# A change to a kernel

A Trainium2 kernel in Tile. Each change is traced through the code before it is run; then its result is given, and at the end why.

## The inputs

From the reference program:

~~~python
kernel_name = 'mk_recurrent_d1_jaxref_r2_9a3359'
_drawn_inputs = setup_inputs
def setup_inputs(seed: int=0):
    np.random.seed(seed)
    _w = jnp.asarray
    def _L0_attn_setup():
        import jax, jax.numpy as jnp
        import numpy as np
        D_MODEL = 512
        N_HEADS = 16
        D_K = D_MODEL // N_HEADS
        WINDOW = 256
        NEG_INF = -1e+30
        key = jax.random.key(seed)
        ks = jax.random.split(key, 9)
        d = D_MODEL
        scale = 0.02
        return {'x': jax.random.normal(ks[0], (1, 1024, d), dtype=jnp.float32), 'Wq': jax.random.normal(ks[1], (d, d), dtype=jnp.float32) * scale, 'bq': jax.random.normal(ks[2], (d,), dtype=jnp.float32) * scale, 'Wk': jax.random.normal(ks[3], (d, d), dtype=jnp.float32) * scale, 'bk': jax.random.normal(ks[4], (d,), dtype=jnp.float32) * scale, 'Wv': jax.random.normal(ks[5], (d, d), dtype=jnp.float32) * scale, 'bv': jax.random.normal(ks[6], (d,), dtype=jnp.float32) * scale, 'Wo': jax.random.normal(ks[7], (d, d), dtype=jnp.float32) * scale, 'bo': jax.random.normal(ks[8], (d,), dtype=jnp.float32) * scale}
    _L0_attn_in = _L0_attn_setup()
    def _L0_ffn_setup():
        import jax, jax.numpy as jnp
        import numpy as np
        MAX_VAL = 100.0
        key = jax.random.key(seed)
        k1, k2, k3 = jax.random.split(key, 3)
        B, S, D_IN, D_OUT = (4, 4096, 512, 512)
        x = jax.random.normal(k1, (B, S, D_IN), dtype=jnp.float32)
        weights = jax.random.normal(k2, (D_OUT, D_IN), dtype=jnp.float32)
        scale = jnp.ones((D_OUT,), dtype=jnp.float32)
        bias = jax.random.normal(k3, (D_OUT,), dtype=jnp.float32)
        return {'x': x, 'weights': weights, 'scale': scale, 'bias': bias}
    _L0_ffn_in = _L0_ffn_setup()
    _d = {'L0_attn_x': _L0_attn_in['x'], 'L0_attn_Wq': _L0_attn_in['Wq'], 'L0_attn_bq': _L0_attn_in['bq'], 'L0_attn_Wk': _L0_attn_in['Wk'], 'L0_attn_bk': _L0_attn_in['bk'], 'L0_attn_Wv': _L0_attn_in['Wv'], 'L0_attn_bv': _L0_attn_in['bv'], 'L0_attn_Wo': _L0_attn_in['Wo'], 'L0_attn_bo': _L0_attn_in['bo'], 'L0_ffn_weights': _L0_ffn_in['weights'], 'L0_ffn_scale': _L0_ffn_in['scale'], 'L0_ffn_bias': _L0_ffn_in['bias']}
    _x0 = _d['L0_attn_x']
    _d['L0_attn_x'] = jax.random.normal(jax.random.fold_in(jax.random.key(seed), 1), (8, 1024, 512), dtype=_x0.dtype)
    del _x0
    return _d
def setup_inputs(seed=0):
    import zlib
    import numpy as np
    out = dict(_drawn_inputs(seed))
    spreads = {'L0_ffn_scale': (1.0, 0.2)}
    factors = {'L0_attn_bq': 22.212, 'L0_attn_bk': 64.0, 'L0_ffn_bias': 3.253}
    for name, (base, spread) in spreads.items():
        noise = np.random.default_rng([zlib.crc32(name.encode()), seed]).standard_normal(out[name].shape)
        drawn = base * np.exp(spread * noise) if base else spread * noise
        out[name] = jnp.asarray(drawn.astype(out[name].dtype))
    for name, factor in factors.items():
        out[name] = (out[name] * factor).astype(out[name].dtype)
    return out
~~~

## The kernel

This version passes the check below.

~~~python
import math
from contextlib import ExitStack
import concourse.bass as bass
import concourse.tile as tile
from concourse import mybir
from concourse.masks import make_identity
from concourse._compat import with_exitstack
F32 = mybir.dt.float32
F32R = mybir.dt.float32r
BF16 = mybir.dt.bfloat16
AF = mybir.ActivationFunctionType
ALU = mybir.AluOpType
AX = mybir.AxisListType
P = 128
B = 8
L = 1024
D = 512
H = 16
DK = D // H
WINDOW = 256
NT = L // P
NC = D // P
NH = P // DK
HALF = 512
EPS = 1e-5
MAX_VAL = 100.0
MASKED = -1e30
LOWEST = -3.0e38
SCALE = 1.0 / math.sqrt(DK)
NW = L // WINDOW
MT = P // NW
assert MT == 32 and DK == 32 and NW == 4
S_QUADS = [
    [(4, 0, 512)],
    [(5, 0, 512)],
    [(6, 0, 512)],
    [(7, 0, 512)],
    [(7, 512, 1024)],
    [(4, 512, 640), (6, 512, 896)],
    [(5, 512, 768), (1, 0, 256)],
    [(3, 0, 512)],
    [(0, 0, 128), (2, 0, 384)],
]
T_QUADS = [
    [(1, 0, 0)],
    [(1, 1, 0)],
    [(1, 2, 0)],
    [(1, 3, 0)],
    [(1, 4, 0)],
    [(1, 5, 128), (1, 7, 384)],
    [(1, 6, 256), (0, 2, 256)],
    [(0, 0, 0)],
    [(0, 1, 128), (0, 3, 384)],
]
NQ = len(T_QUADS)
assert NQ == len(S_QUADS)
FIRST = {1: 0, 0: 6}
LAST = {1: 6, 0: 8}
TOTAL = {1: 0, 0: 7}
@with_exitstack
def tile_gated_window_attention(
    ctx: ExitStack,
    tc: tile.TileContext,
    x: bass.AP,
    wq: bass.AP,
    bq: bass.AP,
    wk: bass.AP,
    bk: bass.AP,
    wv: bass.AP,
    bv: bass.AP,
    wo: bass.AP,
    bo: bass.AP,
    fw: bass.AP,
    fscale: bass.AP,
    fbias: bass.AP,
    out: bass.AP,
):
    nc = tc.nc
    PSUM = bass.MemoryType.PSUM
    def pool(name, bufs, **kw):
        return ctx.enter_context(tc.tile_pool(name=name, bufs=bufs, **kw))
    const = pool("const", 1)
    xpool = pool("xpool", 5)
    xres = pool("xres", 3)
    seq = pool("seq", 2)
    vpool = pool("vpool", 12)
    qk = pool("qk", 3)
    heads = pool("heads", 6)
    probs = pool("probs", 2)
    total = pool("total", 1)
    tmp = pool("tmp", 5)
    parts = pool("parts", 1)
    rows_p = pool("rows", 1)
    small = pool("small", 4)
    spill = pool("spill", 2, space=bass.MemoryType.DRAM)
    ps_q = pool("ps_q", 1, space=PSUM)
    ps_a = pool("ps_a", 2, space=PSUM)
    ps_t = pool("ps_t", 2, space=PSUM)
    ctx.enter_context(tc.manual_schedule())
    def head_rows(h):
        return slice(h * DK, (h + 1) * DK)
    def bank(name, dtype=F32, n=512):
        return ps_t.tile([P, n], dtype, tag="bank", name=name)
    def temp(name):
        return tmp.tile([P, D], F32, tag="tmp", name=name)
    def tokens(a, b, it):
        return a[b].rearrange("(w m) d -> m w d", w=NW)[it * MT : (it + 1) * MT]
    xt = {}
    def load_x(b, it, queue=nc.sync):
        where, tag = (vpool, "v") if (b, it // 4) == (0, 1) else (xpool, "x")
        t = where.tile([P, D], F32, tag=tag, name=f"x_{b}_{it}")
        queue.dma_start(t, tokens(x, b, it))
        xt[b, it] = t
    staged = {}
    def fetch_weight(name, src, tiles, queues):
        staged[name] = [t[:, o, :] for t in tiles for o in range(t.shape[1])]
        n = D // len(tiles)
        for i, t in enumerate(tiles):
            queues[i % len(queues)].dma_start(t, src[i * n : (i + 1) * n, :].rearrange("(o p) d -> p o d", p=P))
    def chunks(where, tag, name):
        t = where.tile([P, NC, D], F32, tag=tag, name=name)
        return [t[:, 0:2, :], t[:, 2:4, :]]
    for it in range(4):
        load_x(0, it, (nc.sync, nc.scalar)[it % 2])
        if it == 1:
            fetch_weight("wk", wk, chunks(probs, "p", "wk_st"), [nc.sync, nc.scalar])
    bias_r = temp("bias_r")[0 : 3 * NC, 0:P]
    for i, src in enumerate((bq, bk, bv)):
        nc.sync.dma_start(bias_r[i * NC : (i + 1) * NC, :], src.rearrange("(c p) -> c p", p=P))
    bias_c = const.tile([P, 3 * NC], F32, name="bias_c")
    bq_c, bk_c, bv_c = (bias_c[:, i * NC : (i + 1) * NC] for i in range(3))
    for it in range(4, NT):
        load_x(0, it)
    fetch_weight("wq", wq, chunks(probs, "p", "wq_st"), [nc.sync])
    fetch_weight("wv", wv, chunks(total, "total1", "wv_st"), [nc.sync])
    fetch_weight("fw", fw, chunks(total, "total0", "fw_st"), [nc.sync])
    rows = {}
    for name, src in (("fscale", fscale), ("fbias", fbias), ("bo", bo)):
        t = const.tile([P, D], F32, name=f"{name}_r")
        nc.sync.dma_start(t, src.partition_broadcast(P))
        rows[name] = t
    fetch_weight(
        "wo", wo,
        [heads.tile([P, 1, D], F32, tag="a0", name=f"wo_st_{o}") for o in range(NC)], [nc.sync],
    )
    ident = const.tile([P, P], F32, name="ident")
    make_identity(nc, ident)
    identb = const.tile([P, P], BF16, name="identb")
    neg_half = const.tile([P, 4], F32, name="neg_half")
    nc.gpsimd.memset(neg_half, -0.5)
    ones = const.tile([P, DK], F32, name="ones")
    nc.gpsimd.memset(ones, 1.0)
    neg1 = const.tile([P, P], BF16, name="neg1")
    nc.gpsimd.memset(neg1, -1.0)
    after = const.tile([P, P], BF16, name="after")
    place_of = const.tile([P, P], BF16, name="place_of")
    stage = temp("stage")[:, 0:P]
    nc.gpsimd.memset(after, 0.0)
    nc.gpsimd.memset(stage, 0.0)
    for h in range(NH):
        own = after[h * MT : (h + 1) * MT, :].rearrange("r (m w) -> r m w", w=NW)
        nc.gpsimd.affine_select(
            out=own, in_=own, compare_op=ALU.is_ge, fill=MASKED, base=0,
            pattern=[[-1, MT], [0, NW]], channel_multiplier=1,
        )
    def more_constants():
        nc.vector.tensor_copy(identb, ident)
        for h in range(NH):
            own = slice(h * MT, (h + 1) * MT)
            nc.vector.tensor_copy(
                stage[own, :].rearrange("r (m w) -> r m w", w=NW),
                ident[own, own].unsqueeze(2).to_broadcast([MT, MT, NW]),
            )
        nc.vector.tensor_copy(place_of, stage)
    class Work:
        def __init__(
            self, cost, run, split=None, edge=False, late=False, ready=None, turn=False,
            opens=False, closes=False, slow=False,
        ):
            self.cost, self.run, self.split = cost, run, split
            self.edge, self.late, self.turn = edge or turn, late, turn
            self.opens, self.closes, self.slow = opens, closes, closes and slow
            self.ready = ready or (lambda: True)
            self.early = False
    wT, turned = {}, set()
    copies = [0]
    def evacuate(dst, src):
        copies[0] += 1
        if copies[0] % 2:
            nc.vector.tensor_copy(dst, src)
        else:
            nc.scalar.copy(dst, src)
    def turn_weight(name):
        def turn(c):
            if c == 0:
                wT[name] = const.tile(
                    [P, NC, D], F32R if name == "fw" else F32, name=f"{name}T"
                )
            dst = wT[name]
            if name == "wk":
                if c == 0:
                    staged["quad"] = ps_q.tile([P, NH, 512], F32, tag="quad", name="wkT")
                ps = staged["quad"][:, c, :]
            else:
                ps = bank(f"{name}T_{c}")
            for o in range(NC):
                nc.tensor.transpose(
                    ps[:, o * P : (o + 1) * P], staged[name][o][:, c * P : (c + 1) * P], ident
                )
            if name == "fw":
                sg = temp(f"sign_{c}")
                nc.vector.tensor_scalar(sg, ps, 0.0, 2.0, ALU.is_ge, ALU.mult)
                nc.vector.tensor_scalar(dst[:, c, :], sg, -1.0, None, ALU.add)
            elif name == "wo":
                nc.scalar.mul(dst[:, c, :], ps, 0.5)
                turned.add(("wo", c))
            elif name == "wk":
                staged["copy", c] = lambda: (
                    nc.vector.tensor_copy(dst[:, c, :], ps) if c % 2
                    else nc.scalar.copy(dst[:, c, :], ps)
                )
            else:
                evacuate(dst[:, c, :], ps)
        return [lambda c=c: turn(c) for c in range(NC)]
    xnT, scaled, normed = {}, set(), set()
    def norm_work(b, half):
        its = range(4 * half, 4 * half + 4)
        mv, rstd, shift_by = {}, {}, {}
        def stats(i, it):
            if i == 0:
                mv[0] = small.tile([P, 4, 2], F32, tag="mv", name=f"mv_{b}_{half}")
            st = small.tile([P, 6], F32, tag="st", name=f"st_{b}_{it}")
            nc.vector.bn_stats(st, xt[b, it])
            nc.vector.bn_aggr(mv[0][:, i, :], st)
        def scale(lo=0, hi=4):
            if lo == 0:
                rstd[0] = small.tile([P, 4], F32, tag="rstd", name=f"rstd_{b}_{half}")
            r = rstd[0][:, lo:hi]
            nc.gpsimd.tensor_scalar(r, mv[0][:, lo:hi, 1], EPS, None, ALU.add)
            nc.gpsimd.tensor_tensor(r, r, neg_half[:, lo:hi], ALU.pow)
            if b == 0:
                return
            shift_by[0] = small.tile([P, 4], F32, tag="nmr", name=f"nmr_{b}_{half}")
            scaled.add((b, half))
            nc.gpsimd.tensor_tensor(shift_by[0], mv[0][:, :, 0], rstd[0], ALU.mult)
            nc.gpsimd.tensor_scalar(shift_by[0], shift_by[0], -1.0, None, ALU.mult)
        def normalise(i, it):
            x = xt[b, it]
            normed.add((b, it))
            if b == 0:
                nc.vector.tensor_scalar(
                    x, x, mv[0][:, i, 0:1], rstd[0][:, i : i + 1], ALU.subtract, ALU.mult
                )
                return
            nc.scalar.activation(
                x, x, AF.Identity, bias=shift_by[0][:, i : i + 1], scale=rstd[0][:, i : i + 1]
            )
        def turn(i, it):
            if (b, half) not in xnT:
                xnT[b, half] = seq.tile([P, NC, HALF], F32, tag="xnT", name=f"xnT_{b}_{half}")
            turned.add((b, it))
            ps = bank(f"xnT_ps_{b}_{it}")
            x = xt.pop((b, it))
            normed.discard((b, it))
            for c in range(NC):
                nc.tensor.transpose(ps[:, c * P : (c + 1) * P], x[:, c * P : (c + 1) * P], ident)
            nc.scalar.copy(
                xnT[b, half][:, :, i * P : (i + 1) * P], ps.rearrange("p (c t) -> p c t", c=NC)
            )
        return (
            [lambda i=i, it=it: stats(i, it) for i, it in enumerate(its)],
            scale,
            [lambda i=i, it=it: normalise(i, it) for i, it in enumerate(its)],
            [lambda i=i, it=it: turn(i, it) for i, it in enumerate(its)],
        )
    def xn_cols(b, it):
        return xnT[b, it // 4][:, :, (it % 4) * P : (it % 4 + 1) * P]
    vt, qt, kt, gd = {}, {}, {}, {}
    def product(name, pairs, cost, after, ready=None, slow=False):
        hold = []
        n = len(pairs)
        def chunk(i, lo=0, hi=512):
            if i == 0 and lo == 0:
                hold.append(bank(name))
            lhsT, rhs = pairs[i]()
            for q in range(NH):
                cols = head_rows(q)
                nc.tensor.matmul(
                    hold[0][cols, lo:hi], lhsT=lhsT[:, cols], rhs=rhs[:, lo:hi],
                    start=(i == 0 and lo == 0), stop=(i == n - 1), skip_group_check=True,
                )
            if i == n - 1 and hi == 512:
                after(hold[0])
        def work(i):
            def piece(lo, hi, split=None):
                return Work(
                    (hi - lo) / 512 * cost, lambda: chunk(i, lo, hi), split, ready=ready,
                    opens=i == 0 and lo == 0, closes=i == n - 1 and hi == 512, slow=slow,
                )
            def split(part):
                at = min(max(64 * math.ceil(part / cost * 8 - 0.3), 192), 320)
                return [piece(0, at), piece(at, 512)]
            return piece(0, 512, split)
        return [work(i) for i in range(n)]
    def values_work(b, it):
        def after(ps):
            vt[b, it] = vpool.tile([P, D], F32, tag="v", name=f"v_{b}_{it}")
            nc.scalar.copy(vt[b, it], ps)
        return product(
            f"v_ps_{b}_{it}",
            [(lambda c=c: (xn_cols(b, it)[:, c, :], wT["wv"][:, c, :])) for c in range(NC)],
            0.86,
            after,
            lambda: (b, it) in turned,
        )
    def heads_work(b, g, half, which):
        w, bias, into = {"q": ("wq", bq_c, qt), "k": ("wk", bk_c, kt)}[which]
        def after(ps):
            if (b, g) not in into:
                into[b, g] = qk.tile([P, L], F32, tag=which, name=f"{which}_{b}_{g}")
            nc.scalar.activation(
                into[b, g][:, half * HALF : (half + 1) * HALF], ps, AF.Identity,
                bias=bias[:, g : g + 1], scale=1.0,
            )
        return product(
            f"{which}_ps_{b}_{g}_{half}",
            [
                (lambda c=c: (wT[w][:, c, g * P : (g + 1) * P], xnT[b, half][:, c, :]))
                for c in range(NC)
            ],
            0.86,
            after,
            lambda: all((b, half * 4 + i) in turned for i in range(4)),
        )
    def gate_work(b, it, plain=False):
        part, y, t = {}, {}, {}
        def split():
            src = xn_cols(b, it)
            for i in range(2):
                part[i] = parts.tile([P, NC, P], F32R, tag=f"x{i}", name=f"x{i}_{b}_{it}", bufs=2)
            nc.scalar.copy(part[0], src)
            nc.gpsimd.tensor_tensor(part[1], src, part[0].bitcast(F32), ALU.subtract)
        def after(ps):
            y[0] = temp(f"y_{b}_{it}")
            nc.vector.tensor_tensor(ps, ps, rows["fscale"], ALU.mult)
            nc.vector.tensor_tensor(y[0], ps, rows["fbias"], ALU.add)
            nc.gpsimd.tensor_scalar(y[0], y[0], MAX_VAL, -MAX_VAL, ALU.min, ALU.max)
        def squash():
            t[0] = temp(f"t_{b}_{it}")
            nc.scalar.activation(t[0], y[0], AF.Tanh, scale=0.5)
        def finish():
            nc.vector.scalar_tensor_tensor(t[0], t[0], 1.0, y[0], ALU.add, ALU.mult)
            if b not in gd:
                gd[b] = spill.tile([NT, P, D], F32, tag="g", name=f"g_{b}")
            nc.sync.dma_start(gd[b][it], t[0])
        squash = Work(0, squash, ready=lambda: 0 in y)
        finish = Work(0, finish, ready=lambda: 0 in t)
        hold = []
        def passes(i):
            if i == 0:
                hold.append(bank(f"y_ps_{b}_{it}"))
            for c in range(NC):
                nc.tensor.matmul(
                    hold[0], lhsT=part[i][:, c, :], rhs=wT["fw"][:, c, :],
                    start=(i == 0 and c == 0), stop=(i == 1 and c == NC - 1),
                )
            if i:
                after(hold[0])
        def both():
            passes(0)
            passes(1)
        if plain:
            main = product(
                f"y_ps_{b}_{it}",
                [(lambda c=c: (xn_cols(b, it)[:, c, :], wT["fw"].bitcast(F32)[:, c, :]))
                 for c in range(NC)],
                0.86,
                after,
                slow=True,
            )
            return None, main, squash, finish
        halves = [
            Work(1.0, lambda: passes(0), edge=True, ready=lambda: bool(part), opens=True),
            Work(1.0, lambda: passes(1), ready=lambda: bool(hold), closes=True, slow=True),
        ]
        main = Work(
            2.0, both, lambda _: halves, edge=True, ready=lambda: bool(part),
            opens=True, closes=True, slow=True,
        )
        split = Work(0, split, ready=lambda: (b, it) in turned)
        return split, [main], squash, finish
    mt = const.tile([P, NT, P], BF16, name="mt")
    nc.gpsimd.memset(mt, 0.0)
    pm = const.tile([P, 2, NT, NH], F32, name="pm")
    nc.gpsimd.memset(pm, LOWEST)
    shift = {}
    def quad(name):
        return ps_q.tile([P, NH, 512], F32, tag="quad", name=name)
    def maxima_quad(b, g, n):
        sc = quad(f"s_{b}_{g}_{n}")
        at, masked = 0, []
        for i, lo, hi in S_QUADS[n]:
            at += hi - lo
            if lo <= i * P < hi:
                masked.append(at // P - 1)
        if masked:
            step = max(masked[-1] - masked[0], 1)
            for h in range(NH):
                rows_h = after[head_rows(h), :].unsqueeze(1)
                nc.tensor.matmul(
                    sc[:, h, :].rearrange("p (a t) -> p a t", t=P)[:, masked[0] :: step, :],
                    lhsT=place_of[head_rows(h), :],
                    rhs=rows_h.to_broadcast([MT, len(masked), P]),
                    start=True,
                    stop=False,
                    skip_group_check=True,
                )
        at = 0
        for i, lo, hi in S_QUADS[n]:
            w = hi - lo
            for h in range(NH):
                nc.tensor.matmul(
                    sc[:, h, at : at + w],
                    lhsT=qt[b, g][head_rows(h), i * P : (i + 1) * P],
                    rhs=kt[b, g][head_rows(h), lo:hi],
                    start=(at == 0 and not masked),
                    stop=True,
                    skip_group_check=True,
                )
            at += w
        at = 0
        for i, lo, hi in S_QUADS[n]:
            w = hi - lo
            nc.vector.tensor_reduce(
                pm[:, 0 if lo == 0 else 1, i, :], sc[:, :, at : at + w], AX.X, ALU.max
            )
            at += w
    def shift_parts(half):
        its = slice(half * 4, half * 4 + 4)
        m = small.tile([P, 4, NH, 4], F32, tag="m", name="m", bufs=2)
        part = mt.rearrange("p i (h r) -> p i h r", h=NH)[:, its]
        both = pm.rearrange("p c i h -> p i h c")[:, its]
        def reduce(out, of, op=ALU.add, **kw):
            with nc.allow_low_precision(reason="parts of a maximum, together exact"):
                nc.vector.tensor_reduce(out, of, AX.X, op, **kw)
        reduce(m[:, :, :, 0], both, ALU.max)
        reduce(part[:, :, :, 0], both, ALU.max)
        reduce(m[:, :, :, 1], part[:, :, :, 0:1], negate=True)
        reduce(m[:, :, :, 2], m[:, :, :, 0:2])
        reduce(part[:, :, :, 1], m[:, :, :, 0:2])
        reduce(m[:, :, :, 3], part[:, :, :, 1:2], negate=True)
        reduce(part[:, :, :, 2], m[:, :, :, 2:4])
    def shift_rows(b, g, half):
        ps = bank(f"mT_ps_{b}_{g}_{half}")
        for i in range(4):
            for h in range(NH):
                nc.tensor.matmul(
                    ps[head_rows(h), i * P : (i + 1) * P],
                    lhsT=mt[:, half * 4 + i, head_rows(h)], rhs=identb,
                    start=(i == 0), stop=True, skip_group_check=True,
                )
        t = rows_p.tile([P, HALF], BF16, tag=f"shift{half}", name=f"shift_{b}_{g}_{half}")
        nc.scalar.copy(t, ps)
        shift[b, g, half] = t
    def segments(n):
        at, segs = 0, []
        for f, j, lo in T_QUADS[n]:
            segs.append((f, j, lo, HALF - lo, at))
            at += HALF - lo
        return segs, at
    pts = {}
    def probs_quad(b, g, n):
        segs, width = segments(n)
        sc = quad(f"t_{b}_{g}_{n}")
        for k, (f, j, lo, w, at) in enumerate(segs):
            for h in range(NH):
                r = slice(h * DK, h * DK + 3)
                nc.tensor.matmul(
                    sc[:, h, at : at + w],
                    lhsT=neg1[r, :],
                    rhs=shift[b, g, f][r, lo : lo + w],
                    start=(k == 0),
                    stop=False,
                    skip_group_check=True,
                )
        for f, j, lo, w, at in segs:
            if j * P >= f * HALF:
                for h in range(NH):
                    nc.tensor.matmul(
                        sc[:, h, at : at + P],
                        lhsT=after[head_rows(h), :],
                        rhs=place_of[head_rows(h), :],
                        start=False,
                        stop=False,
                        skip_group_check=True,
                    )
        for f, j, lo, w, at in segs:
            q0 = f * HALF + lo
            for h in range(NH):
                nc.tensor.matmul(
                    sc[:, h, at : at + w],
                    lhsT=kt[b, g][head_rows(h), j * P : (j + 1) * P],
                    rhs=qt[b, g][head_rows(h), q0 : q0 + w],
                    start=False,
                    stop=True,
                    skip_group_check=True,
                )
        into = [f for f in (0, 1) if TOTAL[f] == n]
        if into:
            pt = total.tile([P, NH, HALF], F32, tag=f"total{into[0]}", name=f"p_{b}_{g}_{n}")
        else:
            pt = probs.tile([P, NH, HALF], F32, tag="p", name=f"p_{b}_{g}_{n}")
        nc.scalar.activation(pt[:, :, :width], sc[:, :, :width], AF.Exp, scale=SCALE)
        pts[b, g, n] = pt
    av = {}
    aT = {}
    def attend_quad(b, g, n):
        segs, _ = segments(n)
        for k, (f, j, lo, w, at) in enumerate(segs):
            first = n == FIRST[f]
            if first:
                av[b, g, f] = ps_a.tile([P, HALF], F32, tag="av", name=f"av_{b}_{g}_{f}")
            for h in range(NH):
                nc.tensor.matmul(
                    av[b, g, f][head_rows(h), lo : lo + w],
                    lhsT=vt[b, j][:, g * P + h * DK : g * P + (h + 1) * DK],
                    rhs=pts[b, g, n][:, h, at : at + w],
                    start=first,
                    stop=(n == LAST[f] and all(s[0] != f for s in segs[k + 1 :])),
                    skip_group_check=True,
                )
    def add_probs(b, g, n, held=False):
        def add(f, m, lo, w, at):
            t, p = pts[b, g, TOTAL[f]], pts[b, g, m]
            n_at_once = max(HALF // w, 1)
            for h in range(0, NH, n_at_once):
                hs = slice(h, h + n_at_once)
                nc.gpsimd.tensor_tensor(
                    t[:, hs, lo : lo + w], t[:, hs, lo : lo + w], p[:, hs, at : at + w], ALU.add
                )
        for f, j, lo, w, at in segments(n)[0]:
            if n > TOTAL[f] and not held:
                add(f, n, lo, w, at)
        for f in (0, 1):
            if n == TOTAL[f] and held:
                for early in range(FIRST[f], n):
                    for f2, j, lo, w, at in segments(early)[0]:
                        if f2 == f:
                            add(f, early, lo, w, at)
    def keep_sum(b, g, f, ps):
        aT[b, g, f] = heads.tile([P, HALF], F32, tag=f"a{f}", name=f"aT_{b}_{g}_{f}")
        nc.scalar.copy(aT[b, g, f], ps)
    def sum_keys(b, g, f):
        ps = bank(f"sum_{b}_{g}_{f}")
        for h in range(NH):
            nc.tensor.matmul(
                ps[head_rows(h), :],
                lhsT=ones,
                rhs=pts[b, g, TOTAL[f]][:, h, :],
                start=True,
                stop=True,
                skip_group_check=True,
            )
        keep_sum(b, g, f, ps)
    sums = {}
    def sum_quad(b, g, n):
        segs, _ = segments(n)
        for k, (f, j, lo, w, at) in enumerate(segs):
            first = n == FIRST[f]
            last = n == LAST[f] and all(s[0] != f for s in segs[k + 1 :])
            if first:
                sums[f] = bank(f"sum_{b}_{g}_{f}")
            for h in range(NH):
                nc.tensor.matmul(
                    sums[f][head_rows(h), lo : lo + w],
                    lhsT=ones,
                    rhs=pts[b, g, n][:, h, at : at + w],
                    start=first,
                    stop=last,
                    skip_group_check=True,
                )
            if last:
                keep_sum(b, g, f, sums[f])
    def invert(b, g, f, part):
        r = aT[b, g, f][:, part * P : (part + 1) * P]
        nc.vector.reciprocal(r, r)
    def normalise_heads(b, g, f, part=None):
        cols = slice(0, HALF) if part is None else slice(part * P, (part + 1) * P)
        nc.vector.tensor_tensor(
            aT[b, g, f][:, cols], av[b, g, f][:, cols], aT[b, g, f][:, cols], ALU.mult
        )
    back = {}
    def output_work(b, it):
        def fetch():
            g = xres.tile([P, D], F32, tag="io", name=f"gb_{b}_{it}")
            nc.sync.dma_start(g, gd[b][it])
            where, tag = (xres, "io") if b + 1 < B else (xpool, "x")
            xr = where.tile([P, D], F32, tag=tag, name=f"xb_{b}_{it}")
            nc.sync.dma_start(xr, tokens(x, b, it))
            back[it] = g, xr
        def after(ps):
            gb, xr = back.pop(it)
            s = temp(f"s_{b}_{it}")
            nc.vector.tensor_tensor(ps, ps, rows["bo"], ALU.add)
            nc.vector.tensor_tensor(s, ps, gb, ALU.mult)
            nc.gpsimd.tensor_tensor(s, s, xr, ALU.add)
            nc.sync.dma_start(tokens(out, b, it), s)
        pairs = [
            (lambda g=g: (aT[b, g, it // 4][:, (it % 4) * P : (it % 4 + 1) * P], wT["wo"][:, g, :]))
            for g in range(NC)
        ]
        return fetch, product(f"o_ps_{b}_{it}", pairs, 0.86, after, lambda: it in back, True)
    def last_output(b, it):
        gb, xr = back.pop(it)
        s = temp(f"s_{b}_{it}")
        def ahead():
            nc.gpsimd.tensor_tensor(s, gb, rows["bo"], ALU.mult)
            nc.gpsimd.tensor_tensor(xr, xr, s, ALU.add)
        def rest():
            for part, queue in enumerate((nc.sync, nc.scalar)):
                at = slice(part * 256, part * 256 + 256)
                ps = bank(f"o_ps_{b}_{it}_{part}")
                for g in range(NC):
                    for h in range(NH):
                        cols = slice((it % 4) * P + h * DK, (it % 4) * P + (h + 1) * DK)
                        nc.tensor.matmul(
                            ps[head_rows(h), 0:256],
                            lhsT=aT[b, g, it // 4][:, cols],
                            rhs=wT["wo"][:, g, at],
                            start=(g == 0),
                            stop=(g == NC - 1),
                            skip_group_check=True,
                        )
                nc.vector.tensor_tensor(s[:, at], ps[:, 0:256], gb[:, at], ALU.mult)
                nc.vector.tensor_tensor(s[:, at], s[:, at], xr[:, at], ALU.add)
                queue.dma_start(tokens(out, b, it)[:, :, at], s[:, at])
        return ahead, rest
    def row_work():
        wide = []
        def spread():
            wide.append(temp("bvb").rearrange("p (c t) -> p c t", c=NC))
            nc.vector.tensor_copy(wide[0], bv_c.unsqueeze(2).to_broadcast([P, NC, P]))
        def after(ps):
            nc.vector.scalar_tensor_tensor(rows["bo"], rows["bo"], 0.5, ps, ALU.mult, ALU.add)
        return spread, product(
            "bo_ps", [(lambda c=c: (wide[0][:, c, :], wT["wo"][:, c, :])) for c in range(NC)], 0.86, after,
            lambda: bool(wide) and all(("wo", c) in turned for c in range(NC)), True,
        )
    STEADY = (
        "V4 G2 V5 q20 | V7 G3 V6 k20 q21 G4 k21",
        "O4 G5 O5 | q30 N0 k30 O6 q31 G6 k31 G7",
        "N1 O7 O0 | O1 k00' V0' q00' O2 O3 q01'",
        "k01' V1' | q11' G0' V2' k10' G1' V3' k11' q10'",
    )
    OPENING = (
        "V2 G0 V3 V4 G1 V5 V7 V6 G2 k20 q21 k21",
        "G3 q20 q30 N0 k30 | G4 q31 G5 k31 G6 V0'",
        "G7 N1 W0 V1' W1 | k00' W2 q00' W3 V2' V3' q01'",
        "k01' G0' | q11' k10' R G1' k11' q10'",
    )
    CLOSING = (
        "V4 V5 | q20 V7 V6 k20 q21 k21",
        "O4 O5 | q30 k30 O6 q31 O7 k31",
        "H2 O0 H3 O1 H4 O2 H5 O3 H6 H7 |",
        "-",
    )
    class Block:
        def __init__(self, at, main):
            self.at, self.main, self.head, self.tail = at, main, [], []
            self.early = False
        def work(self):
            def free(fns):
                return [fn if isinstance(fn, Work) else Work(0, fn) for fn in fns]
            works = free(self.head) + self.main + free(self.tail)
            for w in works:
                w.early = self.early
            return works
    blocks, links = [], []
    def link(i, fn, tail=False):
        links.append((i, fn, tail))
    def plan(b, g, text):
        for word in text.split():
            kind, number = word[0], word.strip("'")[1:]
            bb = b + word.count("'")
            i = len(blocks)
            if kind == "|":
                for block in blocks:
                    block.early = block.early or block.at == (b, g)
                continue
            if kind == "N":
                half = int(number)
                stats, scale, normalise, turn = norm_work(b + 1, half)
                for k in range(4):
                    done = lambda key=(b + 1, 4 * half + k): key in normed
                    there = lambda key=(b + 1, 4 * half + k): key in xt
                    link(
                        i - 5 + (2 + k // 2 if half else 0) + k // 2,
                        Work(0, stats[k], late=True, ready=there),
                    )
                    by = lambda key=(b + 1, half): key in scaled
                    link(i + half + max(1, k), Work(0, normalise[k], ready=by))
                    link(i + half + 2 + k, Work(0.5, turn[k], turn=True, ready=done))
                link(i - 2 + 2 * half, Work(0, scale, late=True, ready=there))
                continue
            if kind == "-":
                main = []
            elif kind in "qk":
                main = heads_work(bb, int(number[0]), int(number[1]), kind)
            elif kind == "V":
                main = values_work(bb, int(number))
            elif kind == "W":
                main = [Work(0.5, turn_weight("wo")[int(number)], turn=True)]
            elif kind == "R":
                spread, main = row_work()
                link(i - 3, spread)
            elif kind == "O":
                fetch, main = output_work(b - 1, int(number))
                link(i - 1, fetch)
            else:
                split, main, squash, finish = gate_work(bb, int(number), kind == "H")
                if split is not None:
                    link(i - 3, split)
                later = 1 if b in (0, B - 1) else 0
                link(i + 2 + later, squash)
                link(i + 3 + later, finish)
            blocks.append(Block((b, g), main))
    for b in range(B):
        for g in range(NC):
            n0 = len(blocks)
            plan(b, g, (OPENING if b == 0 else STEADY if b + 1 < B else CLOSING)[g])
            if b + 1 == B:
                continue
            if g == 0:
                for it in range(4):
                    link(n0 + 1 + it, lambda b=b, it=it: load_x(b + 1, it))
            elif g == 1:
                for k in range(4):
                    ready = lambda key=(b + 1, k - 1): key[1] < 0 or key in turned
                    fn = lambda b=b, it=4 + k: load_x(b + 1, it)
                    link(n0 + 5 + k, Work(0, fn, ready=ready), True)
    for i, fn, tail in links:
        block = blocks[min(max(i, 0), len(blocks) - 1)]
        if isinstance(fn, Work) and fn.cost:
            block.main.insert(len(block.main) - 1, fn)
        elif tail or i >= len(blocks):
            block.tail.append(fn)
        else:
            block.head.append(fn)
    def beside(b, g):
        return [work for block in blocks if block.at == (b, g) for work in block.work()]
    class Beside:
        def __init__(self, work, own):
            self.work = list(work)
            self.own = list(own)
        def share(self):
            even = (sum(w.cost for w in self.work) + sum(self.own)) / len(self.own)
            return even - self.own.pop(0)
        def closes_slowly(self, want):
            for w in self.work:
                want -= w.cost
                if w.slow or want < 0:
                    return w.slow and want > -0.1
            return False
        def turn_ahead(self):
            i = next((i for i, w in enumerate(self.work) if w.turn), None)
            if i is None or not self.work[i].ready():
                return 0
            cost = 0.0
            for w in self.work:
                cost += 0 if w.turn else w.cost
                if cost > 2.4:
                    return 0
                if w.cost and not w.ready():
                    w = self.work.pop(i)
                    w.run()
                    return w.cost
            return 0
        def fill(self, want, kept=None, early=False, turns=1):
            spent, edge, put_off = 0.0, [], []
            since, slow, next_open = 9.0, False, False
            while self.work:
                w = self.work[0]
                if early and not w.early:
                    break
                free = w.cost == 0
                if not (free or w.turn or w.ready()):
                    while edge:
                        edge.pop(0).run()
                if not w.ready() or w.turn and turns < 1:
                    if not (free or w.turn):
                        break
                    turns = 0 if w.turn else turns
                    put_off.append(self.work.pop(0))
                    continue
                if w.late:
                    behind.append(w)
                elif free and kept is not None:
                    kept.append(w)
                elif free or spent + w.cost <= want + 0.1:
                    if w.edge:
                        edge.append(w)
                    else:
                        w.run()
                elif spent > want - (0.3 if w.cost == 1 else 0.1):
                    break
                elif w.split:
                    self.work[0:1] = w.split(want - spent)
                    for part in self.work[:2]:
                        part.early = w.early
                    continue
                elif w.edge:
                    edge.append(w)
                else:
                    w.run()
                if w.opens:
                    next_open = since < 9
                since += w.cost
                if w.closes:
                    since, slow, next_open = 0.0, w.slow, False
                turns -= w.turn
                spent += w.cost
                self.work.pop(0)
            again = []
            for w in edge:
                if w.turn and next_open and (slow or since < 0.8):
                    again.append(w)
                else:
                    w.run()
            self.work[0:0] = again + put_off
            if again:
                spent -= sum(w.cost for w in again)
                spent += self.fill(want - spent, kept, early, 0)
            return spent
    behind = []
    sides = {}
    def side(b, g):
        if (b, g) not in sides:
            old = (b, g) != (0, 0)
            own = [0.35, 0, 0.86 * old, 0, 0, 0, 0, 0.35, 0.86]
            sides[b, g] = Beside(beside(b, g), own)
        return sides[b, g]
    norms = [norm_work(0, half) for half in range(2)]
    warm = ps_a.tile([P, 512], F32, tag="av", name="warm")
    def idle_turns(n):
        for _ in range(n):
            nc.tensor.transpose(warm[:, 0:P], ident, ident)
    idle_turns(36)
    stats, scale, normalise, turn = norms[0]
    key_turns, first_keys = turn_weight("wk"), heads_work(0, 0, 0, "k")
    first_keys = [w.split(0.43) for w in first_keys]
    stats[0]()
    stats[1]()
    scale(0, 2)
    for k in range(2):
        normalise[k]()
    for k in range(2):
        turn[k]()
    idle_turns(4)
    for c in range(NC):
        key_turns[c]()
    staged["copy", 0]()
    stats[2]()
    staged["copy", 2]()
    staged["copy", 1]()
    staged["copy", 3]()
    stats[3]()
    scale(2, 4)
    for k in range(2, 4):
        normalise[k]()
    for low, _ in first_keys:
        low.run()
    ps = ps_a.tile([P, 512], F32, tag="av", name="bias_ps")
    nc.tensor.transpose(ps[:, 0 : 3 * NC], bias_r, ident[0 : 3 * NC, 0 : 3 * NC])
    nc.scalar.copy(bias_c, ps[:, 0 : 3 * NC])
    idle_turns(6)
    for k in range(2, 4):
        turn[k]()
        idle_turns(4)
    for _, high in first_keys:
        high.run()
    more_constants()
    stats, scale = norms[1][:2]
    for k in range(0, 4, 2):
        stats[k]()
        stats[k + 1]()
        scale(k, k + 2)
    for fn in turn_weight("wq"):
        fn()
    for w in heads_work(0, 0, 0, "q"):
        w.run()
    for k in range(4):
        norms[1][2][k]()
        norms[1][3][k]()
    for w in heads_work(0, 0, 1, "q"):
        w.run()
    def woven(works, turns):
        turns = [Work(0.5, fn) for fn in turns]
        return works[:2] + turns[:1] + works[2:] + turns[1:]
    wv_turns, fw_turns = turn_weight("wv"), turn_weight("fw")
    start = heads_work(0, 0, 1, "k")
    start += woven(heads_work(0, 1, 1, "q"), wv_turns[:2])
    start += woven(heads_work(0, 1, 0, "k"), wv_turns[2:])
    start += values_work(0, 0)
    start += woven(heads_work(0, 1, 1, "k"), fw_turns[:2])
    start += woven(heads_work(0, 1, 0, "q"), fw_turns[2:])
    start += values_work(0, 1)
    start = Beside(start, [0] * NQ)
    for n in range(NQ):
        maxima_quad(0, 0, n)
        if n == 6:
            shift_parts(1)
        if n == NQ - 1:
            shift_parts(0)
        start.fill(start.share())
        if n == 7:
            shift_rows(0, 0, 1)
    start.fill(1e9)
    steps = [(b, g, n) for b in range(B) for g in range(NC) for n in range(NQ)]
    for s, (b, g, n) in enumerate(steps):
        last = (b, g) == (B - 1, NC - 1)
        nxt = None if last else (b, g + 1) if g + 1 < NC else (b + 1, 0)
        old = None if (b, g) == (0, 0) else (b, g - 1) if g else (b - 1, NC - 1)
        turn = {0: (b, g, 0), 7: (*nxt, 1) if nxt else None}.get(n)
        add = {LAST[1] + 2: None if last else (b, g, 1), 2: (*old, 0) if old else None}.get(n)
        now, kept = side(b, g), []
        mine = now.own[0]
        share = now.share()
        line = [now, side(*nxt)] if nxt else [now]
        def fill(want, kept=None, turns=1):
            spent = 0.0
            for one in line:
                if spent < want - 0.1:
                    spent += one.fill(want - spent, kept, one is not now, turns)
                if any(w.cost and not w.turn for w in one.work):
                    break
            return spent
        probs_quad(b, g, n)
        if s:
            attend_quad(*steps[s - 1])
            if last and n:
                sum_quad(*steps[s - 1])
            else:
                add_probs(*steps[s - 1], held=True)
        if add:
            sum_keys(*add)
            invert(*add, 0)
        if n == 0 and old is not None:
            invert(*old, 1, 2)
            invert(*old, 1, 3)
        first = nxt is not None and turn and now.closes_slowly(1.2 - mine)
        if first:
            shift_rows(*turn)
        want = max(1.2 + 0.86 * (s == 0) - mine, 0.0) if nxt else share
        spent = fill(want, kept, 0)
        if nxt and spent < want - 0.5:
            spent += fill(want - spent, kept)
        share -= spent
        if turn and not first:
            shift_rows(*turn)
        if nxt is not None:
            maxima_quad(*nxt, n)
            if n == 6:
                shift_parts(1)
            if n == 8:
                shift_parts(0)
        if not last:
            add_probs(b, g, n)
        if add:
            invert(*add, 1)
        if old is not None:
            if n == 0:
                normalise_heads(*old, 1)
            if n == 3:
                invert(*old, 0, 2)
                invert(*old, 0, 3)
            if n == 4:
                normalise_heads(*old, 0)
        if last and n == LAST[1] + 1:
            for part in range(4):
                invert(b, g, 1, part)
            normalise_heads(b, g, 1)
        for w in kept:
            w.run()
        spent = now.fill(1e9) if n == NQ - 1 else 0.0
        if nxt:
            want = max(share, 2.45 if len(S_QUADS[n]) > 1 else 2.35) - spent
            turned_now = now.turn_ahead()
            want -= turned_now
            want -= fill(want, turns=0 if turned_now else 1)
            if want > 0.5:
                want -= fill(want, turns=2)
        if n == NQ - 1:
            if nxt:
                for w in now.work:
                    w.early = True
                side(*nxt).work[0:0] = now.work
            continue
        for w in behind[:2]:
            w.run()
        del behind[:2]
    b, g = B - 1, NC - 1
    attend_quad(b, g, NQ - 1)
    sum_quad(b, g, NQ - 1)
    units = {it: output_work(b, it) for it in range(NT)}
    order = (4, 5, 6, 7, 0, 1, 2, 3)
    for it in order[:2]:
        units[it][0]()
    for i, it in enumerate(order):
        if i + 2 < NT:
            units[order[i + 2]][0]()
        if i + 1 < NT and order[i + 1] < 4:
            invert(b, g, 0, order[i + 1])
            normalise_heads(b, g, 0, order[i + 1])
        if it == order[-1]:
            rest()
            continue
        if it == order[-2]:
            ahead, rest = last_output(b, order[-1])
            ahead()
        for w in units[it][1]:
            w.run()
_INS = [
    "L0_attn_x",
    "L0_attn_Wq",
    "L0_attn_bq",
    "L0_attn_Wk",
    "L0_attn_bk",
    "L0_attn_Wv",
    "L0_attn_bv",
    "L0_attn_Wo",
    "L0_attn_bo",
    "L0_ffn_weights",
    "L0_ffn_scale",
    "L0_ffn_bias",
]
_OUTS = [((B, L, D), "float32")]
def kernel(**inputs):
    import numpy as _np
    import concourse.bacc as _bacc
    import concourse.tile as _tile
    from concourse import mybir as _mybir
    from concourse.bass_utils import run_bass_kernel_spmd as _run
    nc = _bacc.Bacc("TRN2", target_bir_lowering=False, num_devices=1)
    arrays, args = {}, []
    for name in _INS:
        a = _np.ascontiguousarray(inputs[name])
        arrays[f"in_{name}_dram"] = a
        args.append(
            nc.dram_tensor(
                f"in_{name}_dram", a.shape, _mybir.dt.from_np(a.dtype), kind="ExternalInput"
            ).ap()
        )
    for i, (shape, dtype) in enumerate(_OUTS):
        dt = _mybir.dt.from_np(_np.dtype(dtype))
        args.append(nc.dram_tensor(f"out_{i}_dram", shape, dt, kind="ExternalOutput").ap())
    with _tile.TileContext(nc) as tc:
        tile_gated_window_attention(tc, *args)
    r = _run(nc, [arrays], core_ids=[0])
    got = tuple(r.results[0][f"out_{i}_dram"] for i in range(len(_OUTS)))
    return got[0]
~~~

## The check

Each version is built for the chip and then run in the instruction-level simulator with its race detector on. The run must end, and the outputs must be finite and agree with the reference within bounds. A version can fail by a data race, a semaphore race, a deadlock, NaN or inf, wrong values, a read of memory that it has not written, or a refusal by the build. The simulator fills memory that was never written with NaN and refuses most reads of bytes that still belong to an earlier tile. Tile gives a tile its slot at its first write; tiles of one tag take their slots in the order in which the code first writes them, while other ready work may be reordered; a deadlock over slots is found when the kernel is built. The race detector takes semaphore waits and drains, with what follows from them, as order. Queue order serves between TensorE's matmuls and transposes, except in the row-tile case below; on another engine it does not order a compute instruction's write after an earlier compute instruction's read, whatever the distance. It also counts as data races, when nothing orders them, two engines on one PSUM bank and 32-partition quadrant, reads included; two matmuls from different row tiles of one tiling mode into one bank and quadrant; and two Pool instructions in which different Q7 cores both read or both write the same 16 partitions, the cores being counted from each operand's start partition. A wait on an engine's compute instruction covers its earlier compute instructions. Most reads of SBUF or PSUM bytes last written under another tensor's name are refused, padding included.

## Change 1, to the kernel above

~~~diff
--- before.py
+++ after.py
@@ -631,8 +631,8 @@
                             stop=(g == NC - 1),
                             skip_group_check=True,
                         )
-                nc.vector.tensor_tensor(s[:, at], ps[:, 0:256], gb[:, at], ALU.mult)
-                nc.vector.tensor_tensor(s[:, at], s[:, at], xr[:, at], ALU.add)
+                nc.vector.tensor_tensor(ps[:, 0:256], ps[:, 0:256], gb[:, at], ALU.mult)
+                nc.vector.tensor_tensor(s[:, at], ps[:, 0:256], xr[:, at], ALU.add)
                 queue.dma_start(tokens(out, b, it)[:, :, at], s[:, at])
         return ahead, rest
     def row_work():
@@ -658,10 +658,11 @@
         "G7 N1 W0 V1' W1 | k00' W2 q00' W3 V2' V3' q01'",
         "k01' G0' | q11' k10' R G1' k11' q10'",
     )
+    BEFORE_LAST = STEADY[:3] + ("k01' V1' | q11' G0' V2' k10' V3' k11' q10'",)
     CLOSING = (
         "V4 V5 | q20 V7 V6 k20 q21 k21",
         "O4 O5 | q30 k30 O6 q31 O7 k31",
-        "H2 O0 H3 O1 H4 O2 H5 O3 H6 H7 |",
+        "H2 O0 H3 O1 H4 O2 H5 O3 H6 H7 H1 |",
         "-",
     )
     class Block:
@@ -724,10 +725,11 @@
                 link(i + 2 + later, squash)
                 link(i + 3 + later, finish)
             blocks.append(Block((b, g), main))
+    PLANS = [OPENING] + [STEADY] * (B - 3) + [BEFORE_LAST, CLOSING]
     for b in range(B):
         for g in range(NC):
             n0 = len(blocks)
-            plan(b, g, (OPENING if b == 0 else STEADY if b + 1 < B else CLOSING)[g])
+            plan(b, g, PLANS[b][g])
             if b + 1 == B:
                 continue
             if g == 0:
~~~

### Trace

1. The diff, in order.
 - `last_output.rest`: the product with `gb` now goes in place into `ps[:, 0:256]` (PSUM tag "bank"), then `s` is written from `ps` and `xr`.
 - `BEFORE_LAST`: `STEADY` with `G1'` removed from its last string, for b=6.
 - `CLOSING[2]`: gains `H1` after `H7`, before `|`. It uses a PSUM bank, two "tmp" tiles and `gd[7][1]`.
 - `PLANS` selects the strings.

2. Is the PSUM product legal? `ps` is F32, VectorE may write 4-byte elements to PSUM, and each instruction has one PSUM input. The add writes `s[:, at]`, already written in `ahead` by `nc.gpsimd.tensor_tensor(s, gb, rows["bo"], ALU.mult)`, and Pool's later read of it is a tracked dependency. `xr` holds xr + gb·bo, so the value is gb·ps + xr as before. Closed.

3. Does `PLANS` index correctly? 1 + (8−3) + 2 = 8 entries: b=0 opening, 1–5 steady, 6 `BEFORE_LAST`, 7 closing. For b=7, token tile 1's gate now comes only from H1.

4. Are H1's inputs present? `plain=True` reads `xn_cols(7, 1)`, in `xnT[7, 0]`; no later batch takes an "xnT" slot. `gd[7]` already exists from `G0'`. The fetch of `gd[7][1]` is in the final loop, after all side work of (7,3). Values and source bytes hold.

5. Where do H1's squash and finish land? Number the blocks of (7,2): H2 0, O0 1, H3 2, O1 3, H4 4, O2 5, H5 6, O3 7, H6 8, H7 9, H1 10; "-" of (7,3) is 11, the last block. For b=7, `later` is 1, so squash is at i+3 and finish at i+4. H5: 9 and 10. H6: squash 11, finish 12. H7: 12 and 13. H1: 13 and 14. Indices of 12 or more are clamped to the tail of block 11. Its work is therefore S6, F6, S7, F7, S1, F1, all cost 0. Without H1, only the squashes of H6 and H7 would fall there.

6. Do those six run before (7,3)? `|` marks only blocks at (7,2), so block 11 is not early, and `if early and not w.early: break` holds it back. At n=8 of (7,2), `now.fill(1e9)` drains that side, so y6, y7 and y1 are all written by then.

7. Run (7,3). `own` sums to 2.42 and work cost is 0, so even = 0.269. At n=0 the share is 0.269−0.35 = −0.081, and `spent < want - 0.1` is 0 < −0.181, false: nothing runs. At n=1 the share is 0.269 and fill runs with `kept`. S6 is ready and goes to `kept`; F6 needs `0 in t` and is put off; likewise S7 kept, F7 put off, S1 kept, F1 put off. Then `for w in kept: w.run()` issues three tanh writes: t6, t7, t1.

8. Does "tmp", with `tmp = pool("tmp", 5)`, hold them? y6, y7, y1 stay live, because `finish` reads both `t[0]` and `y[0]`. Add t6 and t7: five. t1 is a sixth and needs a release by F6. Without H1 the count would be y6, y7, t6, t7: four.

9. Can F6 run while t1 waits? At n=2 the share is 0.269−0.86, negative, so no fill. F6 is picked up at n=3 and issued at its end. Before that, at n=2, `add` is `(*old, 0)`: `sum_keys` ends in `nc.scalar.copy(aT[b, g, f], ps)`, on ScalarE after t1's tanh. `invert(*add, 0)` then has VectorE read that copy, ahead of F6's `scalar_tensor_tensor` on VectorE.

10. The cycle: t1's tanh (ScalarE) waits for y6's slot; y6 is released by F6 (VectorE); F6 is behind the reciprocal; the reciprocal waits for the ScalarE copy; the copy is behind t1's tanh. The Trainium skill's PSUM page states that ScalarE and VectorE queues are strict FIFO, and `tc.manual_schedule()` leaves the code order in place. The other five slots cannot free up sooner: t6 is read by F6, y7 and t7 by F7, y1 by F1, all later.

11. Weighing: values, operands and PSUM use hold. The slot cycle comes from fixed plan indices and shares, so it is met on every schedule that keeps the code's order. The forecast is a deadlock over the "tmp" slots, found at build.

Verdict before the run: it deadlocks (chance of passing: 6 in 100).

### Result

The version deadlocked.

~~~text
DeadlockException: Deadlock detected!
Tile t_7_1_21660 (needed by I-21661, InstActivation from kernel.py::350) is waiting for a slot of tag 'tmp' of pool 'tmp' (bufs=5); all of that tag's slots are held by t_7_6_21656, t_7_7_21658, y_7_1_21590, y_7_6_21409, y_7_7_21493.
Tile t_7_3_3_21690 (needed by I-21691, InstMatmult from kernel.py::478) is waiting for a slot of tag 'quad' of pool 'ps_q' (bufs=1); all of that tag's slots are held by t_7_3_2_21662.
If the tiles on a line above must be live at the same time, raise bufs= for their tag or give some of them another tag.
  line 1058, in kernel: with _tile.TileContext(nc) as tc:
~~~

## Trying a fix

Steps 7 to 10 found this fault: `t_7_1` is the sixth "tmp" tile, and the five holders `y_7_6`, `y_7_7`, `y_7_1`, `t_7_6`, `t_7_7` are those of step 8. The "quad" line, `t_7_3_3` behind `t_7_3_2`, follows from it. A repair must take H1's squash and finish out of the clamped tail.

~~~diff
--- before.py
+++ after.py
@@ -663,5 +663,5 @@
         "V4 V5 | q20 V7 V6 k20 q21 k21",
         "O4 O5 | q30 k30 O6 q31 O7 k31",
-        "H2 O0 H3 O1 H4 O2 H5 O3 H6 H7 H1 |",
+        "H1 H2 O0 H3 O1 H4 O2 H5 O3 H6 H7 |",
         "-",
     )
~~~

H1 becomes block 0: squash in block 3, finish in block 4. Only H6 and H7 stay in the tail of block 11, with F5 in its head, so y6, y7, t6 and t7 are four once F5 has run. The new risk is the front: y1, y2, t1 and y3 make four, and O1's `s` comes after F1. No space is added. Shifted fill boundaries are the remaining risk, a small one. Chance of passing: 89 in 100.

The patched version passed the check.

The pass confirms that the slot cycle is gone and that the front of `CLOSING[2]` makes no new one. The count of four there leaves out O0's `s`, which can still be live as a fifth tile until its output DMA has read it. The PSUM product was not tested alone, and the patched version was not run on a chip. The patch cures the fault and gives up only H1's late place. "A repair must take H1's squash and finish out" is too strong: issuing F6 before t1's tanh would also break the cycle.

## Why change 1 failed

A sixth tile of a five-slot tag is harmless only if the instruction that frees a slot does not stand, through the in-order queues, behind the write that waits for it. The slot count comes from the code, the queue order from `tc.manual_schedule()`, which leaves the code order in place; that the ScalarE and VectorE queues are strict FIFO is from the Trainium skill's PSUM page. Before the change, F5 stood first in the "-" block, ahead of S6 and S7, so the slots of y5 and t5 came free for t7.

On a chip. The build stops while the instructions are being ordered, so no program exists and nothing reaches a chip.

The trace in hindsight. Steps 8 to 10 decided it.

- Step 5, "only the squashes of H6 and H7 would fall there": this holds among the squashes alone. Without H1, the finishes F5, F6 and F7 fall into the "-" block too.
- Step 7, "At n=1 the share is 0.269": `share` recomputes after `own.pop(0)`, so it is 2.07/8 = 0.259, still enough to fill.
- Step 9, "At n=2 the share is 0.269−0.86": by the same recomputation it is 2.07/7 − 0.86 = −0.564, still negative, so there is no fill.
- Step 8, "Without H1 the count would be y6, y7, t6, t7: four": F5 is then still to run, so y5 and t5 are also live until F5. t7 would be a sixth tile, safe because F5 is issued first.
- Step 10, "The other five slots": besides y6 there are four, as its own list shows.

The result settles the slot cycle. The PSUM product of step 2 was never run by itself, but it also stands in the patched version, which passed.

To carry over. When a work item is added near the end of a fixed plan whose follow-up pieces are clamped to the last block, count which producers run before any consumer there, and compare their live tiles with the tag's `bufs` and the in-order queues.
